# A change to a kernel

A Trainium2 kernel in raw Bass. Each change is traced through the code before it is run; then its result is given, and at the end why.

## The inputs

From the reference program:

~~~python
kernel_name = 'mk_gnn_resnorm_d4_gnn_r32_e7ddc2'
~~~

The reference program's inputs, by name, type and shape:

~~~text
x: float32 [3125, 96]
src: int32 [50000]
dst: int32 [50000]
edge_attr_32: float32 [50000, 32]
edge_weight: float32 [50000]
L1_gnn_W0: float32 [2, 96, 96]
L1_gnn_b0: float32 [2, 96]
L1_gnn_W1: float32 [2, 96, 96]
L1_gnn_b1: float32 [2, 96]
L1_gnn_W2: float32 [2, 192, 96]
L1_gnn_b2: float32 [2, 96]
L3_gnn_W1_msg: float32 [96, 96]
L3_gnn_W1_edge: float32 [32, 96]
L3_gnn_W1_root: float32 [96, 96]
L3_gnn_b1: float32 [96]
L3_gnn_W2_msg: float32 [96, 96]
L3_gnn_W2_edge: float32 [32, 96]
L3_gnn_W2_root: float32 [96, 96]
L3_gnn_b2: float32 [96]
~~~

## The kernel

This version passes the check below. Parts that the changes do not touch are left out, as marked.

~~~python
from contextlib import ExitStack, contextmanager
import concourse.bass as bass
from concourse import mybir
F32 = mybir.dt.float32
F16 = mybir.dt.float16
I32 = mybir.dt.int32
ALU = mybir.AluOpType
ACT = mybir.ActivationFunctionType
AX = mybir.AxisListType
RMAX = bass.bass_isa.ReduceOp.max
P = 128
N, D, E, DE = 3125, 96, 50000, 32
NB = -(-N // P)
NP = NB * P
T = -(-E // P)
EP = T * P
W = 8
NW = -(-N // W)
SLOTS = -(-(T + NW) // 16) * 16
SG = -(-(SLOTS + 8) // P)
BT = -(-(T + NB) // 16) * 16
TG = -(-BT // P)
KEYS = NB * W
KEPT, RANKED, EARLY = 4, 8, 15
STEPS, ALPHA = 16, 0.1
GROUP = 4
GROUPS = [(a, min(GROUP, NB - a)) for a in range(0, NB, GROUP)]
NG = len(GROUPS)
ENDS = 5
HALF = (9, 8)
TURN = sum(HALF)
assert T % TURN == 0
EPS = 1e-5
BIG = 1.0e30
@contextmanager
def stage(nc, tag):
    used = []
    def sem(name):
        used.append(nc.alloc_semaphore(f"{name}_{tag}"))
        return used[-1]
    with ExitStack() as c:
        yield c, sem
    nc.clear_and_free_semaphores(used)
    nc.all_engine_barrier()
# ... lines 45 to 47 left out
    def __init__(self, eng, sem):
        self.eng, self.sem, self.n = eng, sem, 0
    def __call__(self, ins):
        self.n += 1
        ins.then_inc(self.sem, 1)
        self.eng.wait_ge(self.sem, self.n)
def carver(at):
    flat, at_byte = at.rearrange("p i n -> p (i n)"), [0]
    def take(name, shape, dtype):
        count = 1
        for n in shape[1:]:
            count *= n
        size = 2 if dtype == F16 else 4
        start = at_byte[0] // 2
        at_byte[0] += -(-count * size // 64) * 64
        assert at_byte[0] <= 2 * flat.shape[1]
        part = flat[0:shape[0], start:start + count * size // 2]
        part = part if dtype == F16 else part.bitcast(dtype)
        return part.rearrange("p (a b) -> p a b", b=shape[2]) if len(shape) == 3 else part
    return take
def bc_mid(ap, n):
    return ap.unsqueeze(1).to_broadcast([ap.shape[0], n, ap.shape[1]])
def blocks_of(ap):
    return ap.rearrange("p (i f) -> p i f", f=D)
def bc_last(ap, n):
    return ap.unsqueeze(2).to_broadcast([ap.shape[0], ap.shape[1], n])
def square_root(nc, act, m, n, x):
    act.wait_ge(m.var_ready, n)
    nc.scalar.activation(m.sd[:], x, ACT.Sqrt).then_inc(m.root_done, 1)
def inverse_root(nc, v, do, m, n, x):
    v.wait_ge(m.root_done, n)
    do(nc.vector.reciprocal(m.sd[:], m.sd[:]))
    do(nc.vector.tensor_tensor(m.nt[:], m.sd[:], m.sd[:], ALU.mult))
    do(nc.vector.tensor_tensor(m.nt[:], m.nt[:], x, ALU.mult))
    do(nc.vector.tensor_scalar(m.nt[:], m.nt[:], -0.5, 1.5, ALU.mult, ALU.add))
    do(nc.vector.tensor_tensor(x, m.sd[:], m.nt[:], ALU.mult))
def layer_norm(nc, v, do, m, out, t, sq, n):
    centre(nc, do, m, t, sq, slice(0, NB))
    scale_by_deviation(nc, v, do, m, out, t, n)
def centre(nc, do, m, t, sq, blk):
    do(nc.vector.tensor_reduce(m.st1[:, blk], t[:, blk, :], AX.X, ALU.add))
    do(nc.vector.tensor_scalar(m.st1[:, blk], m.st1[:, blk], 1.0 / D, None, ALU.mult))
    do(nc.vector.tensor_tensor(t[:, blk, :], t[:, blk, :], bc_last(m.st1[:, blk], D), ALU.subtract))
    do(nc.vector.tensor_tensor(sq[:, blk, :], t[:, blk, :], t[:, blk, :], ALU.mult))
    do(nc.vector.tensor_reduce(m.st2[:, blk], sq[:, blk, :], AX.X, ALU.add))
def scale_by_deviation(nc, v, do, m, out, t, n):
    nc.vector.tensor_scalar(m.st2[:], m.st2[:], 1.0 / D, EPS, ALU.mult, ALU.add).then_inc(m.var_ready, 1)
    inverse_root(nc, v, do, m, n, m.st2[:])
    do(nc.vector.tensor_tensor(out[:], t[:], bc_last(m.st2[:], D), ALU.mult))
def scale_of(nc, do, m, big, scale, unscale):
    k = m.ki
    do(nc.vector.tensor_scalar(k[:, 0:1], big.bitcast(I32), 23, None, ALU.logical_shift_right))
    do(nc.vector.tensor_copy(m.kf[:], k[:, 0:1]))
    do(nc.vector.tensor_scalar(m.kf[:], m.kf[:], 40.0, None, ALU.max))
    do(nc.vector.tensor_scalar(m.kg[:], m.kf[:], -1.0, 254.0 + 13.0, ALU.mult, ALU.add))
    do(nc.vector.tensor_copy(k[:, 0:1], m.kg[:]))
    do(nc.vector.tensor_scalar(scale.bitcast(I32), k[:, 0:1], 23, None, ALU.logical_shift_left))
    do(nc.vector.tensor_scalar(m.kg[:], m.kf[:], 13.0, None, ALU.subtract))
    do(nc.vector.tensor_copy(k[:, 0:1], m.kg[:]))
    do(nc.vector.tensor_scalar(unscale.bitcast(I32), k[:, 0:1], 23, None, ALU.logical_shift_left))
def prepare(nc, m, d):
    with stage(nc, "prepare") as (c, sem):
        sb = carver(m.at[:, KEPT:EARLY, :])
        dsti = sb("dsti", [P, T], I32)
# ... lines 112 to 140 left out
        stored, read = sem("pointers_stored"), sem("pointers_read")
        slots, rows, offs = sem("slot_rows"), sem("slot_edges"), sem("offsets_stored")
        offr, keys, turned = sem("offsets_read"), sem("slot_keys"), sem("keys_turned")
        b = c.enter_context(nc.Block())
# ... lines 145 to 160 left out
        def _(g):
# ... lines 162 to 167 left out
            for k in range(SG):
                nc.gpsimd.indirect_dma_start(dg[:, k, :], None, d.dst_rows,
                                             bass.IndirectOffsetOnAxis(ti[:, k:k + 1], 0)).then_inc(rows, 16)
                nc.gpsimd.indirect_dma_start(sg[:, k, :], None, d.src_rows,
                                             bass.IndirectOffsetOnAxis(ti[:, k:k + 1], 0)).then_inc(rows, 16)
            g.wait_ge(rows, 32 * SG)
        @b.vector
        def _(v):
# ... lines 176 to 180 left out
            do(nc.vector.tensor_copy(jcol[:], jcoli[:]))
            do(nc.vector.tensor_scalar(m.ident[:], m.row[:, 0:P], m.col[:], None, ALU.is_equal))
            do(nc.vector.tensor_scalar(m.ident16[:], m.row[:, 0:P], m.col[:], None, ALU.is_equal))
            do(nc.vector.tensor_scalar(m.upper[:], m.row[:, 0:P], m.col[:], None, ALU.is_gt))
# ... lines 185 to 195 left out
            do(nc.vector.tensor_tensor(onehi[:].rearrange("p (t i) -> p t i", i=NB), bc_last(hi16[:], NB),
                                       bc_mid(m.row16[:, 0:NB], T), ALU.is_equal))
            v.sem_inc(lowr, 1)
            for k in range(T // TURN):
                for h, (a, n) in enumerate(((0, HALF[0]), (HALF[0], HALF[1]))):
                    v.wait_ge(free, 2 * k + h + 1)
                    if h == 0:
# ... lines 203 to 211 left out
            inverse_root(nc, v, do, m, 1, m.dinv[:])
            v.sem_inc(degs, 1)
            v.wait_ge(prefixed, 1)
            do(nc.vector.tensor_tensor_scan(totincl[:], m.ones[:, 0:NB], m.ps[:, 2, 0:NB], 0.0, ALU.mult, ALU.add))
# ... lines 216 to 225 left out
            do(nc.vector.tensor_tensor(cnt[:], ceil[:], first[:], ALU.subtract))
            do(nc.vector.tensor_scalar(cnt[:], cnt[:], 1.0, None, ALU.max))
            do(nc.vector.memset(junk[:], 1.0))
            do(nc.vector.tensor_tensor_scan(pos[:], junk[:], cnt[:], 0.0, ALU.mult, ALU.add))
# ... lines 230 to 249 left out
            do(ins)
            v.wait_ge(rows, 32 * SG)
            do(nc.vector.tensor_copy(rel[:], dg[:]))
            do(nc.vector.tensor_tensor(rel[:], rel[:], bc_last(b8[:], P), ALU.subtract))
# ... lines 254 to 266 left out
        def _(a):
            a.wait_ge(lowr, 1)
            for k in range(T // TURN):
                if k >= 1:
                    a.wait_ge(lows, 2 * k)
                nc.scalar.activation(places[:], bc_last(lo16[:, k * TURN + HALF[0]:(k + 1) * TURN], P),
                                     ACT.Copy).then_inc(spread, 1)
            square_root(nc, a, m, 1, m.dinv[:])
        @b.tensor
        def _(pe):
            pe.wait_ge(consts, 1)
            nc.tensor.matmul(m.ps[:, 0, 0:NB], zero16[:], zero16[:, 0:NB], start=True, stop=False,
                             skip_group_check=True).then_inc(zeroed, 1)
            pe.wait_ge(zeroed, 1)
            pe.sem_inc(free, 2)
            for k in range(T // TURN):
                for h, (a, n) in enumerate(((0, HALF[0]), (HALF[0], HALF[1]))):
                    pe.wait_ge(lows, 2 * k + h + 1)
                    for j in range(a, a + n):
                        mm = nc.tensor.matmul(m.ps[:, 0, 0:NB], onelo[:, j, :],
                                              onehi[:, (k * TURN + j) * NB:(k * TURN + j + 1) * NB],
                                              start=False, stop=False, skip_group_check=True)
                    mm.then_inc(free, 1)
            pe.wait_ge(free, 2 + 2 * (T // TURN))
            pe.sem_inc(counted, 1)
            pe.wait_ge(degs, 1)
            nc.tensor.matmul(m.ps[:, 1, 0:NB], m.upper[:], m.deg[:], start=True, stop=True)
            nc.tensor.matmul(m.ps[:, 2, 0:NB], m.ones[:], m.deg[:], start=True, stop=True).then_inc(prefixed, 1)
            pe.wait_ge(keys, 1)
            for k in range(SG):
                nc.tensor.transpose(m.ps[:, 4 + k // 4, (k % 4) * P:(k % 4 + 1) * P], rel[:, k, :], m.ident[:])
                mm = nc.tensor.transpose(m.ps[:, 6 + k // 4, (k % 4) * P:(k % 4 + 1) * P], lof[:, k, :], m.ident[:])
            mm.then_inc(turned, 1)
def build_counts(nc, m, d):
    with stage(nc, "build") as (c, sem):
        sb = lambda n, s, t: c.enter_context(nc.sbuf_tensor(n, s, t))
        RING, LEAD, PER, PAIRS = 8, 4, 16, 4
        CUT = RANKED * 5 // 8
# ... lines 305 to 312 left out
        def _(g):
            nc.gpsimd.memset(m.at[:, CUT:RANKED, :], 0.0).then_inc(cleared, 1)
        @b.scalar
        def _(a):
            for n in range(SLOTS // 2):
                a.wait_ge(product, 2 * n + 2)
                if n >= PAIRS:
                    a.wait_ge(added, 2 * (n - PAIRS) + 2)
                nc.scalar.activation(counts[:, n % PAIRS, :, :],
                                     m.ps[:, n % 8, :].rearrange("p (a k) -> p a k", a=2)[:, :, 0:KEYS],
                                     ACT.Copy).then_inc(copied, 1)
        @b.vector
        def _(v):
            nc.vector.memset(m.at[:, 0:CUT, :], 0.0).then_inc(cleared, 1)
            def onehots(s):
                if s >= RING:
                    v.wait_ge(product, s - RING + 1)
                nc.vector.tensor_scalar(onekey[:, s % RING, :], m.row16[:, 0:KEYS], m.keyT[:, s:s + 1], None,
                                        ALU.is_equal)
                nc.vector.tensor_scalar(oneplace[:, s % RING, :], m.row16[:, 0:P], m.lowT[:, s:s + 1], None,
                                        ALU.is_equal).then_inc(onehot, 1)
# ... lines 334 to 337 left out
            for s in range(SLOTS):
                if s % PER == 0:
                    v.load(regs, m.off[0:1, s:s + PER])
                if s + LEAD < SLOTS:
                    onehots(s + LEAD)
                window = m.at[:, :, bass.ds(v.snap(regs[s % PER], min_val=0, max_val=(NW - 1) * W), W)]
                v.wait_ge(copied, s // 2 + 1)
                if s >= 1:
# ... lines 346 to 350 left out
        def _(pe):
            for s in range(SLOTS):
                pe.wait_ge(onehot, s + 1)
                if s >= 16 and s % 2 == 0:
                    pe.wait_ge(copied, s // 2 - 8 + 1)
                nc.tensor.matmul(m.ps[:, s // 2 % 8, 256 * (s % 2):256 * (s % 2) + KEYS], oneplace[:, s % RING, :],
                                 onekey[:, s % RING, :], start=True, stop=True).then_inc(product, 1)
def bucket_ranks(nc, m, d):
    with stage(nc, "ranks") as (c, sem):
        sb = carver(m.at[:, KEPT:RANKED, :])
        inti, hii, onehi, cnt, srci = sb("inti2", [P, T], I32), m.srchi, m.src_blocks, m.row_counts, m.src_early
        dsti = sb("dsti2", [P, T], I32)
        w, rec = sb("w", [P, T], F32), sb("rec", [P, T, 4], I32)
        mask = sb("mask", [P, 2, T], I32)
        run, acc, tmp = sb("run", [P, 2, T], F32), sb("acc", [P, T], F32), sb("tmp", [P, T], F32)
        one = sb("one_row", [P, T], F32)
        tiles, base = sb("tiles", [P, NB], F32), sb("base", [P, NB], F32)
# ... lines 368 to 375 left out
        def _(g):
            nc.gpsimd.memset(m.at[:, RANKED:EARLY, :], 0.0).then_inc(clear, 1)
            g.wait_ge(clear, 1)
        @b.sync
        def _(sp):
            sp.dma_start(dsti[:], d.dst_s).then_inc(ld, 16)
            sp.dma_start(w[:], d.w_s).then_inc(ld, 16)
            sp.wait_ge(cleared, 1)
            for q in range(16):
                n = BT * 4 // 16
                sp.dma_start(d.table.rearrange("(p t) c -> p (t c)", p=P)[:, q * n:(q + 1) * n], zeros[:]).then_inc(tabz, 16)
            sp.wait_ge(made, 1)
            sp.dma_start(d.rec, rec[:]).then_inc(stored, 16)
            sp.wait_ge(tabz, 256)
            sp.wait_ge(stored, 16)
        @b.vector
        def _(v):
# ... lines 393 to 395 left out
            v.wait_ge(ld, 32)
            do(nc.vector.tensor_scalar(inti[:], srci[:], P - 1, None, ALU.bitwise_and))
            nc.vector.tensor_copy(rec[:, :, 0:1], dsti[:].unsqueeze(2))
            nc.vector.tensor_copy(rec[:, :, 1:2], inti[:].unsqueeze(2))
# ... lines 400 to 410 left out
            for i in range(NB + 1):
                if i < NB:
                    nc.vector.tensor_scalar(mask[:, i % 2, :], hii[:], float(i), None, ALU.is_equal)
                if i >= 1:
                    do(nc.vector.copy_predicated(acc[:], mask[:, (i - 1) % 2, :], run[:, (i - 1) % 2, :]))
                if i < NB:
                    do(nc.vector.tensor_tensor_scan(run[:, i % 2, :], one[:], onehi[:, i, :], base[:, i:i + 1],
                                                    ALU.mult, ALU.add))
            do(nc.vector.tensor_copy(rank[:], acc[:]))
# ... lines 420 to 426 left out
        def _(pe):
            nc.tensor.matmul(m.ps[:, 0, 0:NB], m.upper[:], cnt[:], start=True, stop=True)
            nc.tensor.matmul(m.ps[:, 1, 0:NB], m.ones[:], cnt[:], start=True, stop=True).then_inc(summed, 1)
def count_product(nc, m, parts, blk, bank, before=None):
    for s in range(NB):
        if before:
            before(s)
        mm = nc.tensor.matmul(m.ps[:, bank, 0:2 * D], m.at[:, s, blk * P:(blk + 1) * P], parts[:, s, :],
                              start=(s == 0), stop=(s == NB - 1))
    return mm
def appnp(nc, m, d):
    with stage(nc, "l0") as (c, sem):
        sb = lambda n, s, t: c.enter_context(nc.sbuf_tensor(n, s, t))
# ... lines 440 to 453 left out
        NBK = 5
        @b.gpsimd
        def _(g):
            g.wait_ge(mx, 1)
            nc.gpsimd.partition_all_reduce(ga[:], gm[:], P, RMAX).then_inc(amx, 1)
            with g.Fori(0, T // TURN) as k:
                for h, n in enumerate(HALF):
                    g.wait_ge(staged[h], 16 * k + 16)
                    g.sem_inc(turns, 1)
                    for j in range(n):
                        nc.gpsimd.indirect_dma_start(d.table, bass.IndirectOffsetOnAxis(recs[:, h, j, 3:4], 0),
                                                     recs[:, h, j, :], None).then_inc(scat[h], 16)
            for h, n in enumerate(HALF):
                g.wait_ge(scat[h], 16 * n * (T // TURN))
        @b.scalar
        def _(a):
            square_root(nc, a, m, 2, m.st2[:])
        @b.sync
        def _(sp):
            for h, n in enumerate(HALF):
                sp.dma_start(recs[:, h, 0:n, :], d.rec[:, h * HALF[0]:h * HALF[0] + n, :]).then_inc(staged[h], 16)
            with sp.Fori(1, T // TURN) as k:
                for h, n in enumerate(HALF):
                    sp.wait_ge(scat[h], 16 * n * k)
                    sp.dma_start(recs[:, h, 0:n, :], d.rec[:, bass.ds(k * TURN + h * HALF[0], n), :]).then_inc(staged[h], 16)
        @b.vector
        def _(v):
            do = Chain(v, chain)
            do(nc.vector.tensor_tensor(g0[:], m.x[:], bc_last(m.dinv[:], D), ALU.mult))
            nc.vector.tensor_reduce(gm[:], g0[:].rearrange("p i f -> p (i f)"), AX.X, ALU.max, apply_absolute_value=True).then_inc(mx, 1)
            for i in range(NB):
                blk = m.at[:, i, i * P:(i + 1) * P]
# ... lines 486 to 492 left out
            do(nc.vector.tensor_tensor(parts[:, 0, :, D:2 * D], g0[:], parts[:, 0, :, 0:D], ALU.subtract))
            v.sem_inc(ready, NB)
            do(nc.vector.tensor_scalar(g0[:], g0[:], ALPHA, None, ALU.mult))
            do(nc.vector.tensor_scalar(back[:], m.deg[:], 1.0, None, ALU.add))
            do(nc.vector.tensor_tensor(back[:], back[:], m.dinv[:], ALU.mult))
            do(nc.vector.tensor_scalar(back[:], back[:], un[:], None, ALU.mult))
            with v.Fori(0, STEPS // 2) as k:
                for r in range(2 * NB):
                    i, nxt = r % NB, 1 - r // NB
                    v.wait_ge(prod, 2 * NB * k + (r + 1))
                    nc.vector.scalar_tensor_tensor(t1[:, r % 2, :], m.ps[:, r % NBK, 0:D], coef[:, i:i + 1],
                                                   g0[:, i, :], ALU.mult, ALU.add).then_inc(tmp1, 1)
                    v.wait_ge(tmp1, 4 * NB * k + (2 * r + 1))
                    nc.vector.scalar_tensor_tensor(t2[:, r % 2, :], m.ps[:, r % NBK, D:2 * D], coef[:, i:i + 1],
                                                   t1[:, r % 2, :], ALU.mult, ALU.add).then_inc(tmp1, 1)
                    v.wait_ge(tmp1, 4 * NB * k + (2 * r + 2))
                    v.sem_inc(taken, 1)
                    nc.vector.tensor_copy(parts[:, nxt, i, 0:D], t2[:, r % 2, :]).then_inc(high, 1)
                    v.wait_ge(high, 2 * NB * k + (r + 1))
# ... lines 512 to 520 left out
        def _(pe):
            pe.sem_inc(taken, NBK)
            with pe.Fori(0, STEPS // 2) as k:
                for r in range(2 * NB):
                    pe.wait_ge(taken, 2 * NB * k + (r + 1))
                    before = (lambda s: pe.wait_ge(ready, 2 * NB * k + (r + s + 1))) if r % NB == 0 else None
                    count_product(nc, m, parts[:, r // NB], r % NB, r % NBK, before).then_inc(prod, 1)
def sage(nc, m, d, layer):
    with stage(nc, f"l1_{layer}") as (c, sem):
        sb = lambda n, s, t: c.enter_context(nc.sbuf_tensor(n + f"_{layer}", s, t))
# ... lines 531 to 550 left out
        def _(sp):
            sp.dma_start(w0[:], d.W0[layer]).then_inc(wl, 16)
            sp.dma_start(w1[:], d.W1[layer]).then_inc(wl, 16)
            sp.dma_start(w2a[:], d.W2[layer, 0:D, :]).then_inc(wl, 16)
            sp.dma_start(w2b[:], d.W2[layer, D:2 * D, :]).then_inc(wl, 16)
            sp.dma_start(b0[:], d.b0[layer:layer + 1, :].to_broadcast([P, D])).then_inc(wl, 16)
            sp.dma_start(b2[:], d.b2[layer:layer + 1, :].to_broadcast([P, D])).then_inc(wl, 16)
            sp.dma_start(b1[:], d.b1[layer].rearrange("(f a) -> f a", a=1), allow_slow_non_contiguous=True).then_inc(wl, 16)
            sp.wait_ge(wl, 112)
        @b.gpsimd
        def _(g):
            g.wait_ge(mx, 1)
            nc.gpsimd.partition_all_reduce(ga[:], gm[:], P, RMAX).then_inc(amx, 1)
        @b.scalar
        def _(a):
            for g in range(NG + 1):
                if g < NG:
                    n = GROUPS[g][1] * P
                    a.wait_ge(turned, g + 1)
                    if g >= 2:
                        a.wait_ge(nbd, g - 1)
                    nc.scalar.activation(xT[:, g % 2, 0:n], m.ps[0:D, g % 2, 0:n], ACT.Copy).then_inc(xcp, 1)
                if g >= 1:
                    q, n = g - 1, GROUPS[g - 1][1] * P
# ... lines 575 to 581 left out
            for i in range(NB):
                a.wait_ge(aggt, i + 1)
                if i >= 2:
                    a.wait_ge(outb, i - 1)
                nc.scalar.activation(aggT[:, i % 2, :], m.ps[0:D, 4 + i % 2, 0:P], ACT.Copy).then_inc(aggtc, 1)
            square_root(nc, a, m, 3 + layer, m.st2[:])
            if layer == 1:
                square_root(nc, a, m, 5, m.st2[:])
        @b.vector
        def _(v):
# ... lines 592 to 609 left out
            v.wait_ge(outc, NG)
            nc.vector.tensor_reduce(gm[:], nb[:].rearrange("p i f -> p (i f)"), AX.X, ALU.max, apply_absolute_value=True).then_inc(mx, 1)
            v.wait_ge(amx, 1)
            scale_of(nc, do, m, ga[:], scl[:], un[:])
# ... lines 614 to 644 left out
        def _(pe):
            for g in range(NG + 2):
                if g < NG:
# ... lines 648 to 650 left out
                    for j in range(n):
                        tr = nc.tensor.transpose(m.ps[0:D, g % 2, j * P:(j + 1) * P], src[:, a + j, :], m.ident[:])
                    tr.then_inc(turned, 1)
                if 1 <= g <= NG:
# ... lines 655 to 677 left out
            for i in range(NB + 2):
# ... lines 679 to 682 left out
                if 1 <= i <= NB:
                    q = i - 1
                    pe.wait_ge(aggc, q + 1)
                    if q >= 2:
                        pe.wait_ge(aggtc, q - 1)
                    nc.tensor.transpose(m.ps[0:D, 4 + q % 2, 0:P], agg[:, q % 2, :], m.ident[:]).then_inc(aggt, 1)
                if i >= 2:
                    q = i - 2
# ... lines 691 to 695 left out
def weighted_sum(nc, m, d):
    with stage(nc, "l2") as (c, sem):
        sb = lambda n, s, t: c.enter_context(nc.sbuf_tensor(n, s, t))
        R = 16
# ... lines 700 to 702 left out
        ti, tf = sb("target_parts_i", [P, 2, BT], I32), sb("target_parts", [P, 2, BT], F32)
        rows = sb("rows", [P, R, D], F32)
        onew = sb("onew", [P, 4, P], F32)
        sq = sb("sq2", [P, NB, D], F32)
# ... lines 707 to 719 left out
        split = sem("targets_split")
        got = [sem(f"row_{j}_gathered") for j in range(R)]
        hot, prod, add = sem("weighted_onehots"), sem("l2_products"), sem("l2_added")
        b = c.enter_context(nc.Block())
        @b.sync
        def _(sp):
            sp.dma_start(tab[:], d.table.rearrange("(p t) c -> p t c", p=P)).then_inc(loaded, 16)
            sp.dma_start(dsti[:], d.dst_s).then_inc(eld, 16)
            sp.wait_ge(z, 1)
            sp.dma_start(prev[1:P, :], d.dst_s[0:P - 1, T - 1:T], allow_slow_non_contiguous=True).then_inc(ld, 16)
            sp.dma_start(d.xt.rearrange("(p i) f -> p i f", p=P), m.x[:]).then_inc(xst, 16)
            sp.wait_ge(xst, 16)
        @b.gpsimd
        def _(g):
            g.wait_ge(split, 1)
            g.wait_ge(xst, 16)
            for t in range(BT):
                if t >= R:
                    g.wait_ge(prod, R + t - R + 1)
                nc.gpsimd.indirect_dma_start(rows[:, t % R, :], None, d.xt,
                                             bass.IndirectOffsetOnAxis(targets[:, t:t + 1], 0)).then_inc(got[t % R], 16)
        @b.vector
        def _(v):
# ... lines 743 to 773 left out
            do(nc.vector.tensor_tensor(e_end[:], m.rowptr[:], m.deg[:], ALU.add))
            do(nc.vector.tensor_scalar(e_end[:], e_end[:], 1.0, 0.0, ALU.subtract, ALU.max))
            do(nc.vector.tensor_copy(m.endi[:], e_end[:]))
            def stream_of(out, x):
                do(nc.vector.tensor_scalar(out[:], x[:], 1.0 / T, 0.5 / T - 0.5, ALU.mult, ALU.add))
                do(nc.vector.tensor_copy(m.streami[:], out[:]))
                do(nc.vector.tensor_copy(out[:], m.streami[:]))
                do(nc.vector.scalar_tensor_tensor(rem[:], out[:], -float(T), x[:], ALU.mult, ALU.add))
                do(nc.vector.scalar_tensor_tensor(out[:], rem[:], float(T), out[:], ALU.is_ge, ALU.add))
                do(nc.vector.tensor_scalar(rem[:], rem[:], 0.0, None, ALU.is_lt))
                do(nc.vector.tensor_tensor(out[:], out[:], rem[:], ALU.subtract))
                do(nc.vector.tensor_copy(m.streami[:], out[:]))
# ... lines 786 to 795 left out
            regs = [v.alloc_register(f"bucket{j}") for j in range(R)]
            v.sem_inc(add, 8)
            with v.Fori(0, BT // R) as k:
                for j in range(0, R, 4):
                    v.load(regs[j:j + 4], m.bucket[0:1, bass.ds(R * k + j, 4)])
                at = [v.snap(r, min_val=0, max_val=(NB - 1) * D) for r in regs]
                for j in range(R + 1):
                    if j < R:
                        v.wait_ge(prod, R * k + (j + R - 3))
                        nc.vector.tensor_scalar(onew[:, j % 4, :], m.row[:, 0:P], low[:, bass.ds(R * k + j, 1)],
                                                wt[:, bass.ds(R * k + j, 1)], ALU.is_equal,
                                                ALU.mult).then_inc(hot, 1)
                    if j >= 1:
                        q = j - 1
                        v.wait_ge(prod, R * k + (q + R + 1))
                        v.wait_ge(add, R * k + (q + 8))
                        dst = acc[:, bass.ds(at[q], D)]
                        nc.vector.tensor_tensor(dst, dst, m.ps[:, q % 8, 0:D], ALU.add).then_inc(add, 1)
            v.wait_ge(add, BT + 8)
            s = acc[:].rearrange("p (i f) -> p i f", f=D)
            do(nc.vector.tensor_tensor(s, s, m.x[:], ALU.add))
            layer_norm(nc, v, do, m, m.x, s, sq, 6)
        @b.scalar
        def _(a):
            a.wait_ge(ld, 16)
            a.dma_start(m.srci[:], d.src_s).then_inc(wl, 16)
            for k in range(2):
                a.dma_start(m.wmr[:, k, 0:D], d.Wmsg[k]).then_inc(wl, 16)
                a.dma_start(m.wmr[:, k, D:2 * D], d.Wroot[k]).then_inc(wl, 16)
                a.dma_start(m.we[:, k, :], d.Wedge[k]).then_inc(wl, 16)
                a.dma_start(m.bias[:, k, :], d.bias[k].rearrange("(a f) -> a f", a=1).to_broadcast([P, D])).then_inc(wl, 16)
            a.wait_ge(wl, 144)
            square_root(nc, a, m, 6, m.st2[:])
        @b.tensor
        def _(pe):
            pe.wait_ge(tiled, 1)
            for k in range(TG):
                mm = nc.tensor.matmul(m.ps[0:1, 0, k * P:(k + 1) * P], tblock[:, k:k + 1], m.ident[:], start=True,
                                      stop=True)
            mm.then_inc(trow, 1)
            pe.wait_ge(rep, 1)
            nc.tensor.matmul(m.ps[0:D, 1, 0:P], mrep[:], m.ident[:], start=True, stop=True).then_inc(rowd, 1)
            pe.sem_inc(prod, R)
            with pe.Fori(0, BT // R) as k:
                for j in range(R):
                    pe.wait_ge(hot, R * k + (j + 1))
                    pe.wait_ge(got[j], 16 * k + 16)
                    pe.wait_ge(add, R * k + (j + 1))
                    nc.tensor.matmul(m.ps[:, j % 8, 0:D], onew[:, j % 4, :], rows[:, j, :], start=True,
                                     stop=True).then_inc(prod, 1)
class TableSems:
    def __init__(self, sem):
        self.turned, self.xcp = sem("x_turned"), sem("xT_copied")
        self.yd, self.yc = sem("y_product"), sem("y_copied")
def table_products(nc, pe, m, q, x, w, base, ready=None):
    for g in range(NG + 1):
        if g < NG:
            a, n = GROUPS[g]
            if ready:
                ready(a + n - 1)
            if g >= 2:
                pe.wait_ge(q.xcp, base + g - 1)
            for j in range(n):
                tr = nc.tensor.transpose(m.ps[0:D, 5 + g % 2, j * P:(j + 1) * P], x[:, a + j, :], m.ident[:])
            tr.then_inc(q.turned, 1)
        if g >= 1:
            p, (a, n) = g - 1, GROUPS[g - 1]
            pe.wait_ge(q.xcp, base + p + 1)
            if p >= 2:
                pe.wait_ge(q.yc, base + p - 1)
            for j in range(n):
                mm = nc.tensor.matmul(m.ps[:, p % 2, j * D:(j + 1) * D], m.xT[:, (a + j) * P:(a + j + 1) * P], w,
                                      start=True, stop=True)
            mm.then_inc(q.yd, 1)
def table_turned(nc, a_, m, q, base):
    for g, (a, n) in enumerate(GROUPS):
        a_.wait_ge(q.turned, base + g + 1)
        nc.scalar.activation(m.xT[:, a * P:(a + n) * P], m.ps[0:D, 5 + g % 2, 0:n * P], ACT.Copy).then_inc(q.xcp, 1)
def table_copy(nc, v, m, q, base, g):
    a, n = GROUPS[g]
    v.wait_ge(q.yd, base + g + 1)
    nc.vector.tensor_copy(m.ytab[:, a:a + n, :], blocks_of(m.ps[:, g % 2, 0:n * D])).then_inc(q.yc, 1)
def table_store(sp, m, d, q, yst, base):
    for g, (a, n) in enumerate(GROUPS):
        sp.wait_ge(q.yc, base + g + 1)
        sp.dma_start(d.yt.rearrange("(i p) f -> p i f", p=P)[:, a:a + n, :], m.ytab[:, a:a + n, :]).then_inc(yst, 16)
def edge_conv(nc, m, d, layer, out):
    with stage(nc, f"conv_{layer}") as (c, sem):
        sb = lambda n, s, t: c.enter_context(nc.sbuf_tensor(n + f"_c{layer}", s, t))
        root = sb("root", [P, NB, D], F32)
        ea = sb("ea", [DE, TURN, P], F32)
        rows = sb("rows", [P, TURN, D], F32)
        run = sb("run", [P, TURN, D], F32)
        carT, carr, lastT = sb("carT", [D, P], F32), sb("carr", [P, D], F32), sb("lastT", [D, P], F32)
        rg, cg = sb("rg", [P, NB, D], F32), sb("cg", [P, NB, D], F32)
        q, chain, ydone = TableSems(sem), sem("conv_chain"), sem("ends_done")
        yst, eal = sem("y_stored"), [sem("ea_a"), sem("ea_b")]
        got = [sem(f"row_{j}_gathered") for j in range(TURN)]
        runz = sem("run_cleared")
        msg, ran, rst = sem("messages"), sem("running_max"), [sem("run_a"), sem("run_b")]
        lt, sc, ct, cc = sem("last_turned"), sem("carries"), sem("carry_turned"), sem("carry_copied")
        rgd = [sem(f"ends_gathered_{g}") for g in range(NB // ENDS)]
        cgd, res, ost = sem("carries_selected"), sem("result"), sem("out_stored")
        rd, rc = sem("root_product"), sem("root_copied")
        if layer == 0:
            qrep = sb("stream_rep", [P, NB, P], F32)
            spread, ends, seld = sem("streams_spread"), sem("streams_in_rows"), sem("selector_made")
        b = c.enter_context(nc.Block())
        TN = T // TURN
        spans = ((0, HALF[0]), (HALF[0], HALF[1]))
        NBK = 6
        @b.sync
        def _(sp):
            if layer == 0:
                table_store(sp, m, d, q, yst, 0)
            with sp.Fori(0, TN) as k:
                for h, (a, n) in enumerate(spans):
                    sp.wait_ge(msg, TURN * k + a + n)
                    sp.dma_start(ea[:, a:a + n, :], d.eaT[:, bass.ds(k * TURN + a, n), :]).then_inc(eal[h], 16)
            if layer == 0:
                table_store(sp, m, d, q, yst, NG)
                sp.wait_ge(yst, 32 * NG)
            if layer == 1:
                sp.wait_ge(res, 1)
                sp.dma_start(out.rearrange("(i p) f -> p i f", p=P), m.x[:]).then_inc(ost, 16)
                sp.wait_ge(ost, 16)
        @b.gpsimd
        def _(g):
            if layer == 0:
                g.wait_ge(yst, 16 * NG)
            for t in range(T):
                if t >= TURN:
                    g.wait_ge(msg, TURN + t - TURN + 1)
                nc.gpsimd.indirect_dma_start(rows[:, t % TURN, :], None, d.yt,
                                             bass.IndirectOffsetOnAxis(m.srci[:, t:t + 1], 0)).then_inc(got[t % TURN], 16)
            for r in rst:
                g.wait_ge(r, 16 * TN + 16)
            for i in range(NB):
                nc.gpsimd.indirect_dma_start(rg[:, i, :], None, d.run,
                                             bass.IndirectOffsetOnAxis(m.endi[:, i:i + 1], 0)).then_inc(rgd[i // ENDS], 16)
            for r in rgd:
                g.wait_ge(r, 16 * ENDS)
        @b.scalar
        def _(a_):
            if layer == 0:
                table_turned(nc, a_, m, q, 0)
                nc.scalar.activation(qrep[:], bc_last(m.last_stream[:], P), ACT.Copy).then_inc(spread, 1)
            rdram = d.run.rearrange("(p t) f -> p t f", t=T)
            a_.wait_ge(runz, 1)
            for h, (a, n) in enumerate(spans):
                a_.dma_start(rdram[:, a:a + n, :], run[:, a:a + n, :]).then_inc(rst[h], 16)
            with a_.Fori(0, TN) as k:
                for h, (a, n) in enumerate(spans):
                    a_.wait_ge(ran, TURN * k + (a + n + TURN))
                    a_.wait_ge(rst[h], 16 * k + 16)
                    a_.dma_start(rdram[:, bass.ds(k * TURN + a, n), :], run[:, a:a + n, :]).then_inc(rst[h], 16)
            for r in rst:
                a_.wait_ge(r, 16 * TN + 16)
            if layer == 0:
                table_turned(nc, a_, m, q, NG)
            if layer == 1:
                square_root(nc, a_, m, 7, m.st2[:])
        @b.vector
        def _(v):
            do = Chain(v, chain)
            if layer == 0:
                for g in range(NG):
                    table_copy(nc, v, m, q, 0, g)
            nc.vector.memset(run[:], -BIG).then_inc(runz, 1)
            for g, (a, n) in enumerate(GROUPS):
                v.wait_ge(rd, g + 1)
                nc.vector.tensor_tensor(root[:, a:a + n, :], blocks_of(m.ps[:, 2 + g % 2, 0:n * D]),
                                        bc_mid(m.bias[:, layer, :], n), ALU.add).then_inc(rc, 1)
            if layer == 0:
                for g, (a, n) in enumerate(GROUPS):
                    v.wait_ge(ends, g + 1)
                    nc.vector.tensor_scalar(m.sel[:, a * P:(a + n) * P], m.ps[:, 4 + g % 4, 0:n * P], m.col[:], None,
                                            ALU.is_equal).then_inc(seld, 1)
            v.wait_ge(runz, 1)
            v.sem_inc(ran, TURN)
            with v.Fori(0, TN) as k:
                for h, (a, n) in enumerate(spans):
                    for j in range(a, a + n):
                        v.wait_ge(msg, TURN * k + (j + 1 + TURN))
                        if j == a:
                            v.wait_ge(rst[h], 16 * k + 16)
                        nc.vector.scalar_tensor_tensor(run[:, j, :], run[:, (j - 1) % TURN, :],
                                                       m.brk[:, bass.ds(k * TURN + j, 1)],
                                                       m.ps[:, j % NBK, 0:D], ALU.add, ALU.max).then_inc(ran, 1)
                        v.wait_ge(ran, TURN * k + (j + 1 + TURN))
            v.wait_ge(lt, 1)
            do(nc.vector.tensor_copy(lastT[:], m.ps[0:D, 6, 0:P]))
            do(nc.vector.memset(carT[:, 0:1], -BIG))
            nc.vector.tensor_tensor_scan(carT[:, 1:P], m.mrow[:, 0:P - 1], lastT[:, 0:P - 1], -BIG,
                                         ALU.add, ALU.max).then_inc(sc, 1)
            v.wait_ge(ct, 1)
            nc.vector.tensor_copy(carr[:], m.ps[:, 7, 0:D]).then_inc(cc, 1)
            for g in range(NB // ENDS):
                blk = slice(g * ENDS, (g + 1) * ENDS)
                v.wait_ge(cgd, g + 1)
                do(nc.vector.tensor_tensor(cg[:, blk, :], blocks_of(m.ps[:, g, 0:ENDS * D]),
                                           bc_last(m.nocarry[:, blk], D), ALU.add))
            copied = 0
            if layer == 0:
                v.wait_ge(yst, 16 * NG)
            for g in range(NB // ENDS):
                blk = slice(g * ENDS, (g + 1) * ENDS)
                v.wait_ge(rgd[g], 16 * ENDS)
                do(nc.vector.tensor_tensor(rg[:, blk, :], rg[:, blk, :], cg[:, blk, :], ALU.max))
                do(nc.vector.tensor_tensor(rg[:, blk, :], rg[:, blk, :], bc_last(m.some[:, blk], D), ALU.mult))
                do(nc.vector.tensor_tensor(rg[:, blk, :], rg[:, blk, :], root[:, blk, :], ALU.add))
                do(nc.vector.scalar_tensor_tensor(m.y[:, blk, :], rg[:, blk, :], 0.01, rg[:, blk, :], ALU.mult,
                                                  ALU.max))
                if layer == 0:
                    v.sem_inc(ydone, 1)
                    while sum(GROUPS[copied]) <= g * ENDS:
                        table_copy(nc, v, m, q, NG, copied)
                        copied += 1
                if layer == 1:
                    do(nc.vector.tensor_tensor(m.y[:, blk, :], m.y[:, blk, :], m.x[:, blk, :], ALU.add))
                    centre(nc, do, m, m.y, rg, blk)
            if layer == 0:
                for g in range(copied, NG):
                    table_copy(nc, v, m, q, NG, g)
            if layer == 1:
                scale_by_deviation(nc, v, do, m, m.x, m.y, 7)
                v.sem_inc(res, 1)
        @b.tensor
        def _(pe):
            if layer == 0:
                table_products(nc, pe, m, q, m.x, m.wmr[:, 0, 0:D], 0)
            for g, (a, n) in enumerate(GROUPS):
                if g >= 2:
                    pe.wait_ge(rc, g - 1)
                for j in range(n):
                    mm = nc.tensor.matmul(m.ps[:, 2 + g % 2, j * D:(j + 1) * D], m.xT[:, (a + j) * P:(a + j + 1) * P],
                                          m.wmr[:, layer, D:2 * D], start=True, stop=True)
                mm.then_inc(rd, 1)
            if layer == 0:
                pe.wait_ge(q.yc, NG)
                pe.wait_ge(spread, 1)
                for g, (a, n) in enumerate(GROUPS):
                    if g >= 4:
                        pe.wait_ge(seld, g - 3)
                    for j in range(n):
                        mm = nc.tensor.matmul(m.ps[:, 4 + g % 4, j * P:(j + 1) * P], qrep[:, a + j, :], m.ident[:],
                                              start=True, stop=True)
                    mm.then_inc(ends, 1)
                pe.wait_ge(seld, NG)
            pe.wait_ge(rc, NG)
            pe.sem_inc(msg, TURN)
            with pe.Fori(0, TN) as k:
                for h, (a, n) in enumerate(spans):
                    pe.wait_ge(eal[h], 16 * k + 16)
                    for j in range(a, a + n):
                        pe.wait_ge(got[j], 16 * k + 16)
                        pe.wait_ge(ran, TURN * k + (j + TURN - 4))
                        nc.tensor.matmul(m.ps[:, j % NBK, 0:D], ea[:, j, :], m.we[:, layer, :], start=True, stop=False)
                        nc.tensor.matmul(m.ps[:, j % NBK, 0:D], m.ident[:], rows[:, j, :], start=False,
                                         stop=True).then_inc(msg, 1)
            pe.wait_ge(ran, T + TURN)
            nc.tensor.transpose(m.ps[0:D, 6, 0:P], run[:, TURN - 1, :], m.ident[:]).then_inc(lt, 1)
            pe.wait_ge(sc, 1)
            nc.tensor.transpose(m.ps[:, 7, 0:D], carT[:], m.ident[0:D, 0:D]).then_inc(ct, 1)
            pe.wait_ge(cc, 1)
            for g in range(NB // ENDS):
                for j in range(ENDS):
                    i = g * ENDS + j
                    mm = nc.tensor.matmul(m.ps[:, g, j * D:(j + 1) * D], m.sel[:, i * P:(i + 1) * P], carr[:],
                                          start=True, stop=True)
                mm.then_inc(cgd, 1)
            if layer == 0:
                table_products(nc, pe, m, q, m.y, m.wmr[:, 1, 0:D], NG,
                               lambda i: pe.wait_ge(ydone, i // ENDS + 1))
def program(nc, x, src_s, dst_s, w_s, src_rows, dst_rows, eaT, W0, b0, W1, b1, W2, b2,
            Wm1, We1, Wr1, c1, Wm2, We2, Wr2, c2, out):
    dram = lambda n, s, t: nc.dram_tensor(n, s, t).ap()
    d = Names()
    d.x, d.src_s, d.dst_s, d.w_s, d.src_rows, d.dst_rows, d.eaT = x, src_s, dst_s, w_s, src_rows, dst_rows, eaT
    d.W0, d.b0, d.W1, d.b1, d.W2, d.b2 = W0, b0, W1, b1, W2, b2
    d.Wmsg, d.Wedge, d.Wroot, d.bias = [Wm1, Wm2], [We1, We2], [Wr1, Wr2], [c1, c2]
    d.ptr, d.off = dram("ptr", [16 * NB], F32), dram("off", [SG * P], I32)
    d.table, d.rec = dram("table", [P * BT, 4], I32), dram("records", [P, T, 4], I32)
    d.xt, d.yt = dram("x_table", [NP, D], F32), dram("y_table", [NP, D], F32)
    d.run = dram("run_max", [EP, D], F32)
    with ExitStack() as c:
        sb = lambda n, s, t: c.enter_context(nc.sbuf_tensor(n, s, t))
        m = Names()
        m.ps = c.enter_context(nc.psum_tensor("ps", [P, 8, 512], F32))
        m.x = sb("x_sb", [P, NB, D], F32)
        m.row, m.row16, m.col = sb("row", [P, 256], F32), sb("row16", [P, 256], F16), sb("col", [P, 1], F32)
        m.ident, m.ident16 = sb("ident", [P, P], F32), sb("ident16", [P, P], F16)
        m.upper, m.neglow16 = sb("upper", [P, P], F32), sb("neglow16", [P, P], F16)
        m.ones, m.ones16 = sb("ones", [P, P], F32), sb("ones16", [P, P], F16)
        m.deg, m.dinv, m.rowptr = sb("deg", [P, NB], F32), sb("dinv", [P, NB], F32), sb("rowptr", [P, NB], F32)
        m.padcol = sb("padcol", [P, NB], F32)
        m.sd, m.nt = sb("sd", [P, NB], F32), sb("nt", [P, NB], F32)
        m.var_ready, m.root_done = c.enter_context(nc.semaphore("variances")), c.enter_context(nc.semaphore("roots"))
        m.st1, m.st2 = sb("st1", [P, NB], F32), sb("st2", [P, NB], F32)
        m.ki, m.kf, m.kg = sb("ki", [P, 1], I32), sb("kf", [P, 1], F32), sb("kg", [P, 1], F32)
        m.first_tile, m.bucket = sb("first_tile", [P, NB], F32), sb("bucket", [1, BT], I32)
        with ExitStack() as with_at:
            m.at = with_at.enter_context(nc.sbuf_tensor("at", [P, NB, NP], F16))
            with ExitStack() as k:
                m.keyT = k.enter_context(nc.sbuf_tensor("keyT", [P, SG * P], F32))
                m.lowT = k.enter_context(nc.sbuf_tensor("lowT", [P, SG * P], F32))
                m.off = k.enter_context(nc.sbuf_tensor("off_sb", [1, SG * P], I32))
                kept = carver(m.at[:, 0:KEPT, :])
                m.src_early, m.srchi = kept("src", [P, T], I32), kept("src_hi_i", [P, T], I32)
                m.src_blocks, m.row_counts = kept("src_blocks", [P, NB, T], F16), kept("row_counts", [P, NB], F32)
                prepare(nc, m, d)
                bucket_ranks(nc, m, d)
                build_counts(nc, m, d)
            appnp(nc, m, d)
            m.y = with_at.enter_context(nc.sbuf_tensor("y_sb", [P, NB, D], F32))
            sage(nc, m, d, 0)
            sage(nc, m, d, 1)
        m.y = sb("y2_sb", [P, NB, D], F32)
        m.srci = sb("srci_sb", [P, T], I32)
        m.brk = sb("brk", [P, T], F32)
        m.mrow = sb("mrow", [D, P], F32)
        m.endi, m.streami = sb("endi", [P, NB], I32), sb("streami", [P, NB], I32)
        m.sel = sb("stream_selector", [P, NP], F32)
        m.xT, m.ytab = sb("xT_sb", [D, NP], F32), sb("ytab", [P, NB, D], F32)
        m.wmr, m.we = sb("w_msg_root", [D, 2, 2 * D], F32), sb("w_edge", [DE, 2, D], F32)
        m.bias = sb("conv_bias", [P, 2, D], F32)
        m.last_stream = sb("last_stream", [P, NB], F32)
        m.nocarry, m.some = sb("nocarry", [P, NB], F32), sb("some", [P, NB], F32)
        weighted_sum(nc, m, d)
        edge_conv(nc, m, d, 0, out)
        edge_conv(nc, m, d, 1, out)
def kernel(x, src, dst, edge_attr_32, edge_weight, L1_gnn_W0, L1_gnn_b0, L1_gnn_W1, L1_gnn_b1, L1_gnn_W2,
           L1_gnn_b2, L3_gnn_W1_msg, L3_gnn_W1_edge, L3_gnn_W1_root, L3_gnn_b1, L3_gnn_W2_msg,
           L3_gnn_W2_edge, L3_gnn_W2_root, L3_gnn_b2):
    import numpy as np
    import concourse.bacc as bacc
    from concourse.bass_utils import run_bass_kernel_spmd
    def padded(a, rows, value=0):
        a = np.asarray(a)
        out = np.full((rows,) + a.shape[1:], value, a.dtype)
        out[:a.shape[0]] = a
        return out
    s, t = padded(src, EP + P, NP - 1), padded(dst, EP + P, NP - 1)
    ea = padded(edge_attr_32, EP).reshape(P, T, DE)
    arrays = {
        "x": padded(x, NP), "src_s": s[:EP].reshape(P, T), "dst_s": t[:EP].reshape(P, T),
        "w_s": padded(edge_weight, EP).reshape(P, T),
        "src_rows": s.reshape(T + 1, P), "dst_rows": t.reshape(T + 1, P),
        "eaT": np.ascontiguousarray(ea.transpose(2, 1, 0)),
        "W0": L1_gnn_W0, "b0": L1_gnn_b0, "W1": L1_gnn_W1, "b1": L1_gnn_b1, "W2": L1_gnn_W2, "b2": L1_gnn_b2,
        "Wm1": L3_gnn_W1_msg, "We1": L3_gnn_W1_edge, "Wr1": L3_gnn_W1_root, "c1": L3_gnn_b1,
        "Wm2": L3_gnn_W2_msg, "We2": L3_gnn_W2_edge, "Wr2": L3_gnn_W2_root, "c2": L3_gnn_b2,
    }
    nc = bacc.Bacc("TRN2", target_bir_lowering=False, num_devices=1)
    feeds, args = {}, []
    for name, a in arrays.items():
        a = np.ascontiguousarray(a)
        feeds["in_" + name] = a
        args.append(nc.dram_tensor("in_" + name, a.shape, mybir.dt.from_np(a.dtype), kind="ExternalInput").ap())
    args.append(nc.dram_tensor("out", (NP, D), F32, kind="ExternalOutput").ap())
    program(nc, *args)
    got = run_bass_kernel_spmd(nc, [feeds], core_ids=[0])
    return got.results[0]["out"][:N]
~~~

## The check

Each version is built for the chip and then run in the instruction-level simulator with its race detector on. The run must end, and the outputs must be finite and agree with the reference within bounds. A version can fail by a data race, a semaphore race, a deadlock, NaN or inf, wrong values, a read of memory that it has not written, or a refusal by the build. The simulator fills memory that was never written with NaN and refuses most reads of bytes that still belong to an earlier tile.

## Change 1, to the kernel above

~~~diff
--- before.py
+++ after.py
@@ -892,7 +892,8 @@
         yst, eal = sem("y_stored"), [sem("ea_a"), sem("ea_b")]
         got = [sem(f"row_{j}_gathered") for j in range(TURN)]
         runz = sem("run_cleared")
-        msg, ran, rst = sem("messages"), sem("running_max"), [sem("run_a"), sem("run_b")]
+        msg, ran, rst = sem("edge_terms"), sem("running_max"), [sem("run_a"), sem("run_b")]
+        placed = sem("edge_terms_placed")
         lt, sc, ct, cc = sem("last_turned"), sem("carries"), sem("carry_turned"), sem("carry_copied")
         rgd = [sem(f"ends_gathered_{g}") for g in range(NB // ENDS)]
         cgd, res, ost = sem("carries_selected"), sem("result"), sem("out_stored")
@@ -924,10 +925,10 @@
             if layer == 0:
                 g.wait_ge(yst, 16 * NG)
             for t in range(T):
-                if t >= TURN:
-                    g.wait_ge(msg, TURN + t - TURN + 1)
+                g.wait_ge(placed, TURN + t + 1)
                 nc.gpsimd.indirect_dma_start(rows[:, t % TURN, :], None, d.yt,
-                                             bass.IndirectOffsetOnAxis(m.srci[:, t:t + 1], 0)).then_inc(got[t % TURN], 16)
+                                             bass.IndirectOffsetOnAxis(m.srci[:, t:t + 1], 0),
+                                             compute_op=ALU.add).then_inc(got[t % TURN], 16)
             for r in rst:
                 g.wait_ge(r, 16 * TN + 16)
             for i in range(NB):
@@ -944,11 +945,24 @@
             a_.wait_ge(runz, 1)
             for h, (a, n) in enumerate(spans):
                 a_.dma_start(rdram[:, a:a + n, :], run[:, a:a + n, :]).then_inc(rst[h], 16)
-            with a_.Fori(0, TN) as k:
+            a_.sem_inc(placed, TURN)
+            for j in range(TURN):
+                a_.wait_ge(msg, j + 1 + TURN)
+                nc.scalar.activation(rows[:, j, :], m.ps[:, j % NBK, 0:D], ACT.Copy).then_inc(placed, 1)
+            with a_.Fori(1, TN) as k:
                 for h, (a, n) in enumerate(spans):
-                    a_.wait_ge(ran, TURN * k + (a + n + TURN))
-                    a_.wait_ge(rst[h], 16 * k + 16)
-                    a_.dma_start(rdram[:, bass.ds(k * TURN + a, n), :], run[:, a:a + n, :]).then_inc(rst[h], 16)
+                    for j in range(a, a + n):
+                        a_.wait_ge(msg, TURN * k + (j + 1 + TURN))
+                        a_.wait_ge(ran, TURN * k + (j + 1))
+                        nc.scalar.activation(rows[:, j, :], m.ps[:, j % NBK, 0:D], ACT.Copy).then_inc(placed, 1)
+                    a_.wait_ge(ran, TURN * k + (a + n))
+                    a_.wait_ge(rst[h], 16 * k)
+                    a_.dma_start(rdram[:, bass.ds((k - 1) * TURN + a, n), :], run[:, a:a + n, :]).then_inc(rst[h], 16)
+            for h, (a, n) in enumerate(spans):
+                a_.wait_ge(ran, TURN * (TN - 1) + (a + n + TURN))
+                a_.wait_ge(rst[h], 16 * TN)
+                a_.dma_start(rdram[:, (TN - 1) * TURN + a:(TN - 1) * TURN + a + n, :],
+                             run[:, a:a + n, :]).then_inc(rst[h], 16)
             for r in rst:
                 a_.wait_ge(r, 16 * TN + 16)
             if layer == 0:
@@ -976,12 +990,12 @@
             with v.Fori(0, TN) as k:
                 for h, (a, n) in enumerate(spans):
                     for j in range(a, a + n):
-                        v.wait_ge(msg, TURN * k + (j + 1 + TURN))
+                        v.wait_ge(got[j], 16 * k + 16)
                         if j == a:
                             v.wait_ge(rst[h], 16 * k + 16)
                         nc.vector.scalar_tensor_tensor(run[:, j, :], run[:, (j - 1) % TURN, :],
                                                        m.brk[:, bass.ds(k * TURN + j, 1)],
-                                                       m.ps[:, j % NBK, 0:D], ALU.add, ALU.max).then_inc(ran, 1)
+                                                       rows[:, j, :], ALU.add, ALU.max).then_inc(ran, 1)
                         v.wait_ge(ran, TURN * k + (j + 1 + TURN))
             v.wait_ge(lt, 1)
             do(nc.vector.tensor_copy(lastT[:], m.ps[0:D, 6, 0:P]))
@@ -1048,10 +1062,8 @@
                 for h, (a, n) in enumerate(spans):
                     pe.wait_ge(eal[h], 16 * k + 16)
                     for j in range(a, a + n):
-                        pe.wait_ge(got[j], 16 * k + 16)
-                        pe.wait_ge(ran, TURN * k + (j + TURN - 4))
-                        nc.tensor.matmul(m.ps[:, j % NBK, 0:D], ea[:, j, :], m.we[:, layer, :], start=True, stop=False)
-                        nc.tensor.matmul(m.ps[:, j % NBK, 0:D], m.ident[:], rows[:, j, :], start=False,
+                        pe.wait_ge(placed, TURN * k + (j + TURN - 4))
+                        nc.tensor.matmul(m.ps[:, j % NBK, 0:D], ea[:, j, :], m.we[:, layer, :], start=True,
                                          stop=True).then_inc(msg, 1)
             pe.wait_ge(ran, T + TURN)
             nc.tensor.transpose(m.ps[0:D, 6, 0:P], run[:, TURN - 1, :], m.ident[:]).then_inc(lt, 1)
~~~

### Trace

1. The diff, hunk by hunk.
- Semaphores: `msg` keeps its variable under a new string, and `placed` is new.
- GpSimd: each gather now waits `placed >= TURN + t + 1` and uses `compute_op=ALU.add` into `rows[:, t % TURN, :]`.
- ScalarE: it copies PSUM bank `j % NBK` into `rows[:, j, :]`, with a peeled turn 0, `Fori(1, TN)`, and run stores delayed by one turn, then two final stores.
- VectorE: it waits `got[j]` and reads `rows[:, j, :]` instead of PSUM.
- TensorE: it loses the `got` and `ran` waits and the identity matmul, gains a `placed` wait, and has one matmul with start and stop both set.

2. Constants. T = 391, TURN = 17, TN = 23, NBK = 6, and the spans are (0,9) and (9,8). `placed` gets 17 from `a_.sem_inc(placed, TURN)` and then 1 per copy, so tile t placed means 17+t+1. The largest value is 408. The credit and all the copies come from the ScalarE stream, and no copy precedes the credit.

3. Does TensorE overwrite a bank still being read? The wait is `placed >= TURN*k + (j + TURN - 4)`, so at tile t it means t-4 copies, tiles 0 to t-5. Within a turn, j = 6 (t = 6) reuses bank 0 from tile 0; it needs 1 copy and has 2. Across turns, tile 17 (j = 0, bank 0) follows tile 12 (j = 12); it needs 13 copies and waits for 30-17 = 13. Tile 21 (j = 4, bank 4) follows tile 16; it needs 17 and has 17. Tile 22 (j = 5, bank 5) follows tile 11, with slack. The last tile, 390 (j = 16, bank 4), follows tile 384 and has 386 copies. The counts match exactly at the turn edge. PSUM bank conflicts are thus excluded too, since ScalarE reads only banks whose `msg` has arrived.

4. Does ScalarE read a finished product? Turn 0 waits `msg >= j + 1 + TURN`, and later turns wait `TURN*k + (j+1+TURN)`. TensorE adds 17 and then one per matmul in order. The removed second matmul takes its `start=False` with it, and the remaining one writes every element of the 96 columns freshly. The copy legally reads PSUM and writes fp32 SBUF.

5. Could `rows[:, j, :]` be overwritten while needed? For t >= 17 ScalarE waits `ran >= TURN*k + (j+1)`: `ran` starts at 17, so this says tile t-17 was consumed. Tile 17 needs 18, which is tile 0 done; tile 390 (k = 22, j = 16) needs 391, which is tile 373 done. VectorE's consumption came after `got[j]`, so the earlier accumulate landed as well. In turn 0 the buffer has no earlier user.

6. The gather reads its destination now. Who wrote those bytes? GpSimd waits 17+t+1, so copy t has completed on all 96 columns before the DMA is issued. The Trainium skill's DMA page warns that any accumulate beside another access of the same bytes loses writes, and asks for a semaphore wait. Slot j has ScalarE's copy before it (`placed`) and VectorE's read after it (`got[j]`), and a different t on the same slot is 17 tiles away behind `ran`. Each destination row appears once per DMA, while source rows may repeat. The accumulate is issued from GpSimd, which that page requires, and the data are fp32 on both sides, so there is no cast.

7. `got[j]` counts: VectorE waits 16k+16, at k = 0 16 and at k = 22 368. The next DMA on the same semaphore starts only after `placed` for t+17, which needs `ran` for t, which follows this wait. No two increments groups overlap.

8. Did TensorE's removed `got` wait guard anything else? The `ea` refill waits on `msg`: k = 1, h = 0 needs 26, tile 8 finished. TensorE waits `eal[h] >= 16k+16` before each span, so each `eal` has one DMA in flight. The layer 0 rewrite of `d.yt` waits on later `q.yc` values; those copies follow VectorE's loop, which waited for every `got`. The later writes into banks 0 to 4 and 6, 7 follow `pe.wait_ge(ran, T + TURN)`, which through `got` and `placed` implies ScalarE's last bank reads.

9. Run stores. In loop k, span h, ScalarE waits `ran >= 17k + a + n`, which is turn k-1 complete through a+n-1 because of the 17 credit. It waits `rst[h] >= 16k`: the initial store plus k-1 stores. k = 1, h = 0: `ran >= 26`, `rst[0] >= 16`, stored to rows 0 to 8, with the initial store of the same DRAM rows landed. k = 22: `rst >= 352`, storing turn 21. The final stores wait `ran >= 374+a+n+17`; h = 1 gives 408, the last value. They wait `rst >= 368` = 16 + 22*16, and end at 384 = `16*TN+16`, which GpSimd also awaits. Every turn is stored exactly once, at the right offsets.

10. Does VectorE overwrite `run` under a delayed store? At j = a it waits `rst[h] >= 16k+16`: k = 1 gives 32, the store of turn 0. The neighbouring read `run[:, (j - 1) % TURN, :]` is read against read with a store.

11. Is there a cycle from the delay? VectorE at turn k, span 0 needs store (k-1, 0), issued after ScalarE places tiles 0 to 8 of turn k. Those copies need `ran` of turn k-1 tiles 0 to 8 and `msg` of turn k, never `ran` of turn k. TensorE at those tiles needs earlier `placed` and `ea`, whose refill needs only turn k-1 messages. Span 1: VectorE needs store (k-1, 1), issued after placing 9 to 16, which needs `ran` of turn k-1 up to tile 16; VectorE reaches that after store (k-2, 1), issued in loop k-1. For k = 1 the predecessor is the initial store. GpSimd needs only `placed`, so each gather proceeds even if VectorE is stopped at j = a. No cycle closes.

12. Entry order: in layer 0 ScalarE finishes `table_turned` and `qrep` before this loop, and TensorE and VectorE reach theirs without needing `placed`. The later `table_turned` comes after the final stores, as its producers wait for `ydone`, which needs completed runs and gathers. The second layer starts with fresh semaphores after the stage barrier, and all gathers were awaited by VectorE.

13. Values: the copy plus gathered y gives the same sum as the removed identity matmul, apart from rounding. VectorE's `scalar_tensor_tensor` has `run` and `rows`, both SBUF from partition 0, so no quadrant mismatch arises. One more semaphore is small beside the 256 on the core, of which some are reserved. The slice `(k - 1) * TURN + a` starts at 0 for k = 1 and ends inside 391.

14. Weighing: no fault emerges. The riskiest new access is the accumulating gather into `rows`, closed before by `g.wait_ge(placed, TURN + t + 1)` and after by `v.wait_ge(got[j], 16 * k + 16)`. What remains is how the builder treats `compute_op` on a gather into SBUF; the skill speaks of indirect accumulates in SBUF. The forecast is a pass.

Verdict before the run: it passes the check (chance of passing: 84 in 100).

### Result

The version passed the check. It also gave the right result on a Trainium2 chip.

## Why change 1 passed

A near version failed with a data race:

~~~text
PsumBankConflict: PSUM bank conflict (core 0): PE WRITE(ps) and the earlier Activation READ(ps) both use PSUM bank 0, partitions 0-31, and nothing orders them: the earlier instruction is Activation instruction #531 and engine PE is only synchronized with Activation instructions through #530.
Prior Instruction I-23032 : ACT Activation wait:S[edge_terms_conv_0]>=30 out=[dt.float32@rows_c0_set+1152:[[1632, 128], [1, 96]]] in=[dt.float32@ps_set:[[4096, 128], [1, 96]], 0, 1, 0] func=ActivationFunctionType.Copy  update:S[edge_terms_placed_conv_0]++1
[cut]
~~~

From that version to this one:

~~~diff
--- before.py
+++ after.py
@@ -1063,5 +1063,5 @@
                     pe.wait_ge(eal[h], 16 * k + 16)
                     for j in range(a, a + n):
-                        pe.wait_ge(placed, TURN * k + (j + TURN - 5))
+                        pe.wait_ge(placed, TURN * k + (j + TURN - 4))
                         nc.tensor.matmul(m.ps[:, j % NBK, 0:D], ea[:, j, :], m.we[:, layer, :], start=True,
                                          stop=True).then_inc(msg, 1)
~~~

The tightest place is the reuse of PSUM banks at a turn edge. Six banks serve 17 tiles, and `j % NBK` restarts each turn, so bank 0 goes from tile 12 straight to tile 17, only five tiles later. The line `pe.wait_ge(placed, TURN * k + (j + TURN - 4))` asks at k = 1, j = 0 for 30. That is 17 of credit plus 13 copies, tile 12 included.

The near version's `- 5` asks for 29, which covers copies 0 to 11 only. Its message names exactly this pair: the Activation read waits `edge_terms` >= 30 (12 + 1 + 17), its output offset 1152 is 12 * 96, and the bank is 0. The PE write is likely tile 17, as the message prints no PE index. Within a turn, reuse is six tiles apart, so `- 5` would suffice there. The rule that nothing may leave two engines unordered on one bank and quadrant comes from the message and from the Trainium skill's PSUM page.

The accumulating gather is also fenced. `g.wait_ge(placed, TURN + t + 1)` puts the copy before it, `v.wait_ge(got[j], 16 * k + 16)` puts the read after it, and `a_.wait_ge(ran, TURN * k + (j + 1))` guards the next overwrite. The near version on a chip: not run.

The trace in hindsight. The forecast was right. Step 3 decided it: it found that tile 17 needs 13 copies and waits for 30, and that tile 21 needs 17 and has 17, margins of zero. One copy fewer is the near version's race. Step 8's list of later banks leaves out bank 5, which `table_products` writes in layer 0, but those writes also follow `pe.wait_ge(ran, T + TURN)`. Step 14 ranks the gather above the bank edge, though step 3 had already closed that edge. Its open doubt about `compute_op` on a gather into SBUF is settled by the passing check and the right result on the chip. No step rested on left-out lines.

To carry over. When a PSUM ring indexed by `j % NBK` gets a new reader and its wait moves to a new semaphore, count the required copies at the turn edge, where 17 tiles over 6 banks shorten the reuse distance to five.
